# A change to a kernel

A Trainium2 kernel in raw Bass. Each change is traced through the code before it is run; then its result is given, and at the end why.

## The inputs

From the reference program:

~~~python
kernel_name = 'mk_gnn_resnorm_d2_gnn_r8_07e23e'
~~~

The reference program's inputs, by name, type and shape:

~~~text
x: float32 [6250, 128]
src: int32 [100000]
dst: int32 [100000]
edge_attr_16: float32 [100000, 16]
L0_gnn_Wl: float32 [3, 128, 128]
L0_gnn_bl: float32 [3, 128]
L0_gnn_Wr: float32 [3, 128, 128]
L1_gnn_Wf: float32 [128, 272]
L1_gnn_bf: float32 [128]
L1_gnn_Ws: float32 [128, 272]
L1_gnn_bs: float32 [128]
L1_gnn_bn_gamma: float32 [128]
L1_gnn_bn_beta: float32 [128]
L1_gnn_ln_gamma: float32 [128]
L1_gnn_ln_beta: float32 [128]
~~~

## The kernel

This version passes the check below. Parts that the changes do not touch are left out, as marked.

~~~python
import concourse.bass as bass
from concourse import mybir
from concourse.alu_op_type import AluOpType as ALU
from contextlib import ExitStack
P = 128
N = 6250
E = 100000
F = 128
ED = 16
NW = -(-N // P)
NP = NW * P
QT = 4
NT = -(-E // (P * QT)) * QT
EP = NT * P
# ... lines 15 to 17 left out
NS = -(-(NT + NW - 1) // UB) * UB
NG = NS // G
NC = -(-NS // P)
# ... lines 21 to 24 left out
FA = F + 1
NQ = NT // QT
RQ = 12
SU = RQ * QT
AHEAD = 10
OHS = 4
RC = 7
SPAN = 12
KT = 256
GT = 10
NGR = -(-KT // GT)
KP = NGR * GT
ROWS = 8 * 14
CH = NT // ROWS
NTG = NT - KT
QG = NTG // QT
QD = -(-NGR // QT)
QL = QG + QD
IT = 7
TURNS = NGR
DTURNS = 9
PT = 2
DP = NGR // PT
NI1, NI2 = TURNS * IT, DTURNS * IT
NI = NI1 + NI2
LEAD, LEAD2 = NI1 - (QG + NW - 1), NI2 - (DP + NW - 1)
NIC = 2
# ... lines 52 to 65 stand in the diff
WOVEN = PAIRS_OF_TURNS * 2 + 1
LOOK = 2
COUNTS_AT = [2] * 10 + [3, 3, 2, 2]
COUNTS_LAST = [2, 3, 3, 2, 4, 3, 3]
SPLITS_AT = [[0], [1, 2], [3, 4], [5], [6]]
FIRST_SLOTS = 6
EA_TURNS = 16
EA_C = EP * ED // P // EA_TURNS
EA_GROUPS = [(0, 0), (0, 1), (0, 2), (1, 0), (1, 1), (1, 2), (2, 0), (2, 1)]
PAD = 1 << 20
EPS = 1e-5
# ... lines 77 to 83 stand in the diff
    ACT = mybir.ActivationFunctionType
    X = mybir.AxisListType.X
    ctx = ExitStack()
    with ctx:
        def sb(name, shape, dt=f32):
# ... lines 89 to 93 left out
        def every_partition(row, n):
            return bass.AP(row.tensor, row.offset, [[0, P], [1, n]])
# ... lines 96 to 98 left out
        dst_sorted = dram("dst_sorted", (NT, P), i32)
# ... lines 100 to 109 left out
        dense_dram = dram("dense_dram", (NGR * P, FA))
        counts_dram = dram("counts_dram", (NGR * P, NW * P), bf16)
        shared = sb("shared", [P, NW * F + UB * 2 * F])
        x_sb = shared[:, 0:NW * F]
        acc = sb("acc", [P, NW * FA])
# ... lines 115 to 117 left out
        dlo = sb("dlo", [P, NC * P])
        regs = sb("regs", [1, 3 * NC * P], i32)
        q_regs = sb("q_regs", [1, 6 * NIC * P], i32)
        srcT_sb = sb("srcT_sb", [P, NT], i32)
# ... lines 122 to 125 left out
        iota = sb("iota", [P, P])
# ... lines 127 to 140 left out
        q_ring = shared[:, NW * F + UB * 2 * F - RC * QT * 2 * F:NW * F + UB * 2 * F]
        msg = shared[:, 0:SU * FA].rearrange("p (u f) -> p u f", f=FA)
        idx = sb("idx", [P, SU], i32)
        work = sb("work", [P, 9728])
        hr = work[:, 0:896].rearrange("p (u f) -> p u f", f=F)
        hT = work[:, 896:1792].rearrange("p (u f) -> p u f", f=F)
        def hr_of(it):
            return work[:, bass.ds(it % 2 * 6272, CW * F)].rearrange("p (u f) -> p u f", f=F)
        h_two = [work[:, k * 896:(k + 1) * 896].rearrange("p (u f) -> p u f", f=F) for k in range(2)]
        h_all = pq[:, 0:NW * F].rearrange("p (w f) -> p w f", f=F)
        Y_STAGE, Q_STAGE = 1792, 1792
        oh4 = work[:, 6328:6328 + OHS * QT * P].rearrange("p (h u f) -> p h u f", h=OHS, f=P)
        counts = work[:, 0:NW * P // 2].bitcast(bf16).rearrange("p (h r) -> p h r", r=P)
        dense_st = [work[:, 3136 + k * FA:3136 + (k + 1) * FA] for k in range(3)]
        dense_in = work[:, 0:NGR * FA]
# ... lines 156 to 162 stand in the diff
        part_sum, part_sq = work[:, 6400:6400 + P], work[:, 6528:6528 + P]
        x1c = work[:, 5376:6272].rearrange("p (u f) -> p u f", f=F)
        oh = work[:, 0:2048].rearrange("p (g t f) -> p g t f", g=GB, t=G)
        ohT = work[:, 2048:3072].rearrange("p (g t f) -> p g t f", g=2, t=G)
        pre = work[:, 3072:5120].rearrange("p (g t f) -> p g t f", g=2, t=G)
# ... lines 168 to 170 left out
        ea_sb = sb("ea_sb", [P, RC * QT * P], bf16)
        f_oh = sb("f_oh", [P, P])
        src_c = ea_sb[:, 0:2 * NTG].bitcast(i32)
        cell_cols = ea_sb[:, 2 * NTG:2 * NTG + 6 * KP].bitcast(f32).rearrange("p (v k) -> p v k", v=3)
        tile_slots = [work[:, 8376 + k * (SLOT_E // 2):8376 + (k + 1) * (SLOT_E // 2)].bitcast(bf16) for k in range(3)]
        tile_slots += [work[:, 5376 + k * (SLOT_E // 2):5376 + (k + 1) * (SLOT_E // 2)].bitcast(bf16) for k in range(2)]
        tile_slots.append(ea_sb[:, 2 * NTG + 6 * KP:2 * NTG + 6 * KP + SLOT_E])
        assert 8376 + 3 * (SLOT_E // 2) <= 9450 and 5376 + 2 * (SLOT_E // 2) <= 6328 and len(tile_slots) == CSLOT and 2 * NTG + 6 * KP + SLOT_E <= RC * QT * P and 3136 + 3 * FA <= EA_AT and NGR * FA <= EA_AT
        Y_AT = RQ * QT * FA
        assert Y_AT + (NW - IN_PQ) * YB // 2 <= NW * F + UB * 2 * F and IN_PQ * YB // 2 <= NW * F and IN_PQ % CW == 0
        yp_pq = pq[:, 0:IN_PQ * YB // 2].bitcast(bf16)
        yp_sh = shared[:, Y_AT:Y_AT + (NW - IN_PQ) * YB // 2].bitcast(bf16)
        def y_parts(w, n):
            a, w_ = (yp_pq, w) if w < IN_PQ else (yp_sh, w - IN_PQ)
            return a[:, w_ * YB:(w_ + n) * YB].rearrange("p (u f) -> p u f", f=YB)
        c_at = [0]
        def scratch(n, rows=ROWS, dt=f32):
            t_ = shared[0:rows, c_at[0]:c_at[0] + n]
            c_at[0] += n
            assert c_at[0] <= NW * F + UB * 2 * F
            return t_ if dt == f32 else t_.bitcast(dt)
        dn_i, sn_i = scratch(CH * P, dt=i32), scratch(CH * P, dt=i32)
        hi_i, lo_i = scratch(CH * P, dt=i32), scratch(CH * P, dt=i32)
        assert c_at[0] >= FIRST_SLOTS * QT * FA
        sn_f, dn_f = scratch(CH * P), scratch(CH * P)
        cell_n, lo_f = scratch(CH * P), scratch(CH * P)
        iota_n = scratch(NTG, P)
# ... lines 198 to 212 left out
        perms = [pq[0:ROWS, 2400 + k * (NTG + KP):2400 + (k + 1) * (NTG + KP)] for k in range(4)]
        perms += [work[0:ROWS, at_:at_ + NTG + KP] for at_ in (3584, 6328, 8320)]
        assert 2400 + 4 * (NTG + KP) <= NW * F
# ... lines 216 to 225 left out
        def two(t_, c, a, b):
            o = c % 2 * (2 * CW)
            return t_[:, o + (0 if a else CW):o + (2 * CW if b else CW)]
# ... lines 229 to 231 left out
        at = [0]
        def part(n, dt=f32):
            v = pq[:, at[0]:at[0] + n]
            at[0] += n
            return v if dt == f32 else v.bitcast(dt)
        d_nat = part(NT + 1, i32)
        d_f = part(NT + 1)
        junk = part(NT)
        edge_row = work[:, 4480:4480 + NT].bitcast(i32)
# ... lines 241 to 249 left out
        NB = NW + 1
# ... lines 251 to 283 left out
        ps = ctx.enter_context(nc.psum_tensor("ps", [P, 8, 512], f32))
# ... lines 285 to 310 left out
        s_ea = [sem(f"s_ea{g}") for g in range(RC)]
        s_load = [sem(f"s_load{q}") for q in range(RC)]
        s_piece = [sem(f"s_piece{p_}") for p_ in range(2)] + s_ea[RC - 2:RC]
# ... lines 314 to 349 left out
        def _(sp):
# ... lines 351 to 353 left out
            for name in FROM_ONE:
                sp.sem_inc(s[name], 3 if name == "counts_put" else 1)
# ... lines 356 to 374 left out
            with sp.If(unsorted > 0):
                sp.wait_ge(s["srcT_in"], 16)
                sp.wait_ge(s["nat_in"], 32)
                for p_, (from_dst, from_src, from_ea) in enumerate((
                        (dst, src, ea), (low_dst.rearrange("e o -> (e o)"), low_src.rearrange("e o -> (e o)"), low_ea))):
                    if p_:
                        sp.wait_ge(s["f_scattered"], NT * 48)
                    with sp.Fori(0, NT) as t:
                        sp.wait_ge(s["f_free"], t + (p_ * NT + 1))
# ... lines 384 to 388 left out
                sp.wait_ge(s["f_scattered"], 2 * NT * 48)
# ... lines 390 to 434 left out
            def sage_quads(layer):
                def quad(it, q, done):
# ... lines 437 to 445 left out
                    sp.wait_ge(s_quad[q], it * 64 + (layer * (QG // RQ) + 1) * 64)
                    sp.sem_inc(s["landed"], 1)
                def turn(it):
                    n = RQ if not isinstance(it, int) or it == 0 else RQ - AHEAD
                    first = it * RQ + (4 * NIC * P + AHEAD - RQ)
# ... lines 451 to 498 left out
            def give_indices(q, at):
                sp.dma_start(idx[:, q * QT:(q + 1) * QT], srcT_sb[:, bass.ds(at, QT)]).then_inc(s_load[q], 16)
            def give_edges(q, at):
                sp.dma_start(ea_sb[:, q * QT * P:(q + 1) * QT * P], ea_parts[:, bass.ds(at, QT * P)]).then_inc(s_ea[q], 16)
            def conv_quad(m, q, first, last):
                if not (first and q < 2):
                    sp.wait_ge(s_ea[(q - 2) % RC], (m if q < 2 else m + 1) * 16 + ea_given((q - 2) % RC))
                    sp.sem_inc(s["ea_landed"], 1)
                    sp.wait_ge(s_quad[(q - 2) % RC], (m if q < 2 else m + 1) * (QT * 16) + SAGE_LANDED)
# ... lines 508 to 535 left out
            for q in (RC - 2, RC - 1):
                sp.wait_ge(s_ea[q], NQ // RC * 16 + ea_given(q))
                sp.sem_inc(s["ea_landed"], 1)
                sp.wait_ge(s_quad[q], NQ // RC * QT * 16 + SAGE_LANDED)
# ... lines 540 to 555 left out
            sp.dma_start(out[last + nfull * P:N, :], hr[0:rest, nfull, :]).then_inc(s["o_written"], 16)
            sp.wait_ge(s["o_written"], 16 * (NCH + 1))
        @block.gpsimd
        def _(pool):
# ... lines 560 to 575 left out
            gp.affine_select(out=mask[:, :], in_=mask[:, :], compare_op=ALU.is_gt, fill=0.0,
                             base=N - (NW - 1) * P, pattern=[[0, P]], channel_multiplier=-1).then_inc(s["const"], 1)
# ... lines 578 to 582 left out
            with pool.If(unsorted > 0):
                for p_, (to_dst, to_src, to_ea) in enumerate(((low_dst, low_src, low_ea), (fb_dst, fb_src, fb_ea))):
                    with pool.Fori(0, NT) as t:
                        pool.wait_ge(s["f_pos"], t + (p_ * NT + 1))
# ... lines 587 to 591 left out
                        pool.wait_ge(s["f_scattered"], t * 48 + (p_ * NT + 1) * 48)
# ... lines 593 to 599 left out
            def sage_gathers(layer):
                def gathers(it, q):
                    pool.wait_ge(s_idx[q], it * 16 + index_given(q, layer * (QG // RQ) + 1))
# ... lines 603 to 609 left out
                if layer == 0:
                    first = FIRST_SLOTS * QT
                    pool.wait_ge(s["chosen"], 9)
                    gp.memset(msg[:, 0:first, F:FA], 1.0).then_inc(s["ones_col"], 1)
# ... lines 614 to 617 left out
                    gp.memset(msg[:, first:SU, F:FA], 1.0).then_inc(s["ones_col"], 1)
# ... lines 619 to 634 left out
            with pool.Fori(0, NQ // RC) as m:
                for q in range(RC):
                    pool.wait_ge(s_load[q], m * 16 + (GIVEN + (32 if q < FIRST_LOADS else 16)))
                    pool.wait_ge(s["slot_free"], m * RC + q + 1)
# ... lines 639 to 644 left out
        def _(pe):
# ... lines 646 to 680 left out
            with pe.If(unsorted > 0):
                for p_, bins in enumerate((P, NB)):
                    pe.wait_ge(s["cnt"], 2 + p_)
                    te.matmul(ps[:, 6, 0:bins], lhsT=ones[:, :], rhs=f_less[:, 0:bins], start=True, stop=True).then_inc(s["S"], 1)
                    with pe.Fori(0, NT) as t:
                        pe.wait_ge(s["f_onehot"], t + (p_ * NT + 1))
# ... lines 687 to 690 left out
            te.matmul(iota_ps, lhsT=ident[:, :], rhs=iota[:, :], start=True, stop=True).then_inc(s["tables_put"], 1)
# ... lines 692 to 702 left out
            for c in range(CH):
                te.matmul(ps[:, 6, 0:KP], lhsT=column(cell_n, c), rhs=perms[c][:, NTG:NTG + KP], start=c == 0, stop=c == CH - 1)
                last = te.matmul(ps[:, 7, 100:100 + KP], lhsT=column(lo_f, c), rhs=perms[c][:, NTG:NTG + KP], start=c == 0, stop=c == CH - 1)
# ... lines 706 to 745 left out
            def sage_sums(layer):
# ... lines 747 to 751 left out
                def load_turn(it):
                    pe.reg_load(t_regs, q_regs[0:1, bass.ds(it * IT, IT)])
                    pe.reg_load(g_regs, q_regs[0:1, bass.ds(it * IT + NIC * P, IT)])
                    for i in range(IT):
                        pe.reg_alu(q_needed[i], t_regs[i], 1, ALU.max)
                        if layer:
                            pe.reg_alu(q_needed[i], q_needed[i], layer * QG, ALU.add)
                    return [pe.snap(r, min_val=0, max_val=(RQ - 1) * QT * FA) for r in g_regs]
# ... lines 760 to 771 stand in the diff
                    pe.wait_ge(s["landed"], q_needed[i])
                    for u in range(QT):
                        last = te.matmul(ps[:, SUM_BANKS[i], 0:FA], lhsT=oh4[:, OH_SLOTS[i], u, :],
                                         rhs=shared[:, bass.ds(place + u * FA, FA)], start=u == 0, stop=u == QT - 1)
                    last.then_inc(s["summed"], 1)
                def multiply(it):
                    pe.wait_ge(s["counts_put"], it * (GT * 2) + (layer * KP + GT) * 2 + 3)
                    pe.wait_ge(s["reduced"], it + (layer * NGR + 1))
                    pe.wait_ge(s["y_split"], NCH)
                    for w in range(NW):
                        last = te.matmul(ps[:, DENSE_BANK, 0:YB - 1], lhsT=counts[:, w, :], rhs=y_parts(w, 1)[:, 0, 0:YB - 1],
                                         start=w == 0, stop=w == NW - 1)
                    last.then_inc(s["multiplied"], 1)
                def multiply_piece(it, p_):
                    pe.wait_ge(s_piece[p_], it * 16 + ((layer - 1) * NGR + layer * tails(p_) + 1) * 16)
                    if p_ == 0:
                        pe.wait_ge(s["reduced"], it + (layer * NGR + 1))
                    pe.wait_ge(s["y_split"], layer * NCH + -(-PIECES[p_][1] // CW))
                    for w in range(*PIECES[p_]):
                        last = te.matmul(ps[:, DENSE_BANK, 0:YB - 1], lhsT=counts[:, w, :], rhs=y_parts(w, 1)[:, 0, 0:YB - 1],
                                         start=w == 0, stop=w == NW - 1)
                    last.then_inc(s["counted"], 1)
                def load_pairs(turn):
                    pe.reg_load(d_regs, q_regs[0:1, bass.ds(turn * IT + (NIC * P + NI1), IT)])
                    return [pe.snap(r, min_val=0, max_val=(NGR - PT) * FA) for r in d_regs]
                def pair_item(turn, i, place):
                    pe.wait_ge(s["counts_put"], turn * IT + (pairs_added(layer) + i + 1 - sum_back(i)))
                    pe.wait_ge(s["cells"], turn * IT + (KP + layer * (NI2 + LOOK) + i + 1))
                    for u in range(PT):
                        last = te.matmul(ps[:, DENSE_BANK + SUM_BANKS[i], 0:FA], lhsT=oh_pair[:, SUM_BANKS[i], u, :],
                                         rhs=work[:, bass.ds(place + u * FA, FA)], start=u == 0, stop=u == PT - 1)
                    last.then_inc(s["multiplied"], 1)
                def pairs_ready():
                    pe.wait_ge(s["reduced"], (layer + 1) * NGR + 1)
                    pe.wait_ge(s_piece[0], (layer * (NGR + 1) + 1) * 16)
                def counts_before(m, position, counts_at):
                    for k in range(sum(counts_at[0:position]), sum(counts_at[0:position + 1])):
                        count(m * (3 * GT), k, k % CSLOT)
                if layer:
# ... lines 811 to 819 left out
                    for i in range(IT):
                        item(WOVEN - 1, i, places[i])
                        for group, p_ in {0: ((0, 0), (0, 1)), 1: ((0, 2), (0, 3)), 3: ((1, 0), (1, 1)), 4: ((1, 2), (1, 3))}.get(i, ()):
                            multiply_piece(NGR - 2 + group, p_)
                else:
                    with pe.Fori(0, PAIRS_OF_TURNS) as m:
                        for half_ in range(2):
                            places = load_turn(m * 2 + half_)
                            for i in range(IT):
                                counts_before(m, half_ * IT + i, COUNTS_AT)
# ... lines 830 to 853 left out
            def sage_layer(layer):
                sage_sums(layer)
                pe.wait_ge(s["added_items"], (layer + 1) * NI1 + OHS)
                pe.wait_ge(s["counts_put"], pairs_added(layer + 1))
# ... lines 858 to 896 left out
            pe.wait_ge(s["counts_put"], pairs_added(3))
# ... lines 898 to 1018 left out
        def _(act):
            sc = nc.scalar
            a3_ = acc[:, :].rearrange("p (w f) -> p w f", f=FA)
# ... lines 1022 to 1028 left out
            def first_copy(it):
# ... lines 1030 to 1032 left out
                sc.copy(y_staged(it % 2), ps_first(it % 2)[:, 0:CW, :]).then_inc(s["prod_act"], 2)
            def first_res_copy(it):
                act.wait_ge(s["r0"], it + 1)
                sc.copy(chunk(res, it, F), ps_first((NCH + it) % 2)[:, 0:CW, :]).then_inc(s["prod_dve"], 2)
# ... lines 1037 to 1051 left out
            def parts_stored(n):
                act.wait_ge(s["ea_written"], n * (16 * len(EA_GROUPS)) + 16 * (len(EA_GROUPS) + NGR))
# ... lines 1054 to 1060 left out
            def sage_counts(layer):
# ... lines 1062 to 1072 left out
                    act.wait_ge(s["permuted"], 4)
                elif layer == 1:
                    act.wait_ge(s["rowsf"], 1)
                for c in range(2):
                    read_y(c)
# ... lines 1078 to 1089 stand in the diff
                    alone(act)
                    act.dma_start(dense_dram[bass.ds(it * P, P), :], dense_st[slot]).then_inc(s["dense_sent"], 16)
                def attributes(it, half_, step):
                    if step == 0:
                        if not isinstance(it, int) or it > 0:
# ... lines 1095 to 1102 left out
                def store_counts(it):
                    act.wait_ge(s["counts_put"], it * (GT * 2) + (GT * 2 + 3))
                    alone(act)
                    act.dma_start(counts_dram[bass.ds(it * P, P), :], counts.rearrange("p h r -> p (h r)")).then_inc(s["ea_written"], 16)
                def load_piece(it, p_):
                    a, b = PIECES[p_]
                    act.dma_start(counts[:, a:b, :].rearrange("p h r -> p (h r)"), counts_dram[bass.ds(it * P, P), a * P:b * P])\
                        .then_inc(s_piece[p_], 16)
                def group(m, j):
# ... lines 1112 to 1115 left out
                    for k in range(GT):
                        evict(m * (3 * GT), j * GT + k, k)
# ... lines 1118 to 1122 left out
                def next_piece(g, p_):
                    act.wait_ge(s["counted"], g * len(PIECES) + (pieces_used(layer) + p_ + 1))
# ... lines 1125 to 1142 left out
                if layer == 0:
# ... lines 1144 to 1151 left out
                    act.wait_ge(s["multiplied"], NGR + 1)
                    act.wait_ge(s["ea_written"], NGR * 16)
                else:
                    act.wait_ge(s["ea_written"], NGR * 16)
# ... lines 1156 to 1174 left out
                    act.wait_ge(s["counted"], pieces_used(layer + 1))
                act.wait_ge(s["dense_sent"], (layer + 1) * (NGR * 16) + 1)
                alone(act)
                act.dma_start(dense_in.rearrange("p (u f) -> p u f", f=FA), dense_dram.rearrange("(u p) f -> p u f", p=P)).then_inc(s_piece[0], 16)
# ... lines 1179 to 1189 left out
            for layer in range(2):
# ... lines 1191 to 1198 left out
                for it in range(NCH):
# ... lines 1200 to 1204 left out
                    sc.copy(y_staged(it % 2, 0, 4), ps_first(it % 2)[:, 0:4, :]).then_inc(s["prod_act"], 2)
# ... lines 1206 to 1211 left out
            def inverse_deviation(k, n, ve_, rs_, used):
# ... lines 1213 to 1215 left out
                sc.activation(rs_[:, :], ve_[:, :], ACT.Ln).then_inc(s["rs_" + k], 1)
                act.wait_ge(s["rs_" + k], n * 2 + 1)
                sc.activation(rs_[:, :], rs_[:, :], ACT.Exp, scale=-0.5).then_inc(s["rs_" + k], 1)
# ... lines 1219 to 1230 left out
            def copy_x1(it):
                act.wait_ge(s["x1_p"], it * 4 + 1)
                for k, wins in enumerate(QUADS):
                    act.wait_ge(s["x1_tr"], it * 2 + k + 1 + 1)
                    sc.copy(hT[:, wins[0]:wins[-1] + 1, :], ps_tr[:, wins[0]:wins[-1] + 1, :]).then_inc(s["x1_copied"], 1)
# ... lines 1236 to 1253 left out
            def conv_step(j, slot):
                g = j - 2
                if ok(g):
# ... lines 1257 to 1260 left out
                    sc.activation(log_, pre[:, slot % 2, :, :], ACT.Abs).then_inc(s["absd"], 1)
                if ok(j - 3):
                    act.wait_ge(s["spd"], j - 3 + 2)
                    sc.activation(gates[:, :, 0:F], gates[:, :, 0:F], ACT.Exp, scale=-1.0).then_inc(s["sigd"], 1)
                if ok(g):
                    act.wait_ge(s["absd"], g + 1)
                    sc.activation(log_, log_, ACT.Exp, scale=-1.0).then_inc(s["expd"], 1)
# ... lines 1268 to 1270 left out
                    sc.activation(ps_log, log_, ACT.Ln, bias=1.0).then_inc(s["logd"], 1)
                if ok(j):
                    act.wait_ge(s["oh_tr"], j + 1)
                    act.wait_ge(s["pre_ready"], j + 3)
                    sc.copy(ohT[:, slot % 2, :, :], ps_ohT).then_inc(s["oh_copied"], 1)
# ... lines 1276 to 1287 left out
            sc.copy(ln_col[:, :], ps[:, 2, 0:2 * P:P]).then_inc(s["ln_put"], 1)
# ... lines 1289 to 1294 left out
            sc.activation(small[:, 1, :], small[:, 0, :], ACT.Ln).then_inc(s["bv_rs"], 1)
            act.wait_ge(s["bv_rs"], 1)
            sc.activation(small[:, 1, :], small[:, 1, :], ACT.Exp, scale=-0.5).then_inc(s["bv_rs"], 1)
# ... lines 1298 to 1320 left out
        def _(dve):
# ... lines 1322 to 1324 left out
            def link(ins):
                chain[0] += 1
                ins.then_inc(s["dve"], 1)
                dve.wait_ge(s["dve"], base_chain[0] + chain[0])
# ... lines 1329 to 1332 left out
            def row(r, a=0, b=NB):
# ... lines 1334 to 1347 left out
            v.tensor_scalar(first_below, w128[:, :], d_f[:, 0:1], None, ALU.is_gt).then_inc(s["compared"], 1)
            link(v.tensor_tensor(junk, d_f[:, 1:NT + 1], d_f[:, 0:NT], ALU.subtract))
            link(v.tensor_reduce(sch[:, TK, 0:1], junk, X, ALU.min))
            v.tensor_scalar(sch[:, S0, NB:NB + 1], sch[:, TK, 0:1], 0.0, None, ALU.is_lt).then_inc(s["cnt"], 1)
# ... lines 1352 to 1378 left out
            with dve.If(unsorted > 0):
                f0 = s["f_counted"]
                n_f = 0
                for p_, bins in enumerate((P, NB)):
# ... lines 1383 to 1398 left out
                    if p_:
                        v.tensor_copy(row(S_, 0, NB), ps[:, 6, 0:NB]).then_inc(f0, 1)
# ... lines 1401 to 1405 left out
                    with dve.Fori(0, NT) as t:
                        dve.wait_ge(s["fl"], t * 48 + (p_ * NT + 1) * 48)
# ... lines 1408 to 1415 left out
                        v.tensor_scalar(f_oh[:, 0:bins], iota[:, 0:bins], fcol[:, 1:2], None, ALU.is_equal)\
                            .then_inc(s["f_onehot"], 1)
                        dve.wait_ge(s["f_rank"], t + (p_ * NT + 1))
# ... lines 1419 to 1425 left out
            assert chain[0] == n_before
            def of_tile(t_):
                return t_.unsqueeze(2).to_broadcast([ROWS, CH, P])
# ... lines 1429 to 1441 left out
            link(v.tensor_scalar(t_fit, t_fit, float(SPAN), None, ALU.is_lt))
# ... lines 1443 to 1446 left out
            link(v.tensor_scalar(cell_n, cell_n, float(SPAN), None, ALU.mult))
# ... lines 1448 to 1452 left out
            v.scalar_tensor_tensor(out=t_sel, in0=t_incl, scalar=KT + 0.5, in1=t_fit, op0=ALU.is_lt, op1=ALU.mult)
            link(v.tensor_tensor(t_excl, t_incl, t_fit, ALU.subtract))
            link(v.tensor_scalar(t_excl, t_excl, float(KT), None, ALU.min))
# ... lines 1456 to 1461 left out
            for c in range(CH):
                v.tensor_scalar(perms[c][:, 0:NTG], iota_n[0:ROWS, :], t_pos[:, c:c + 1], None, ALU.is_equal)
                v.tensor_scalar(perms[c][:, NTG:NTG + KP], iota_n[0:ROWS, 0:KP], t_rank[:, c:c + 1], None, ALU.is_equal).then_inc(s["chosen"], 1)
            dve.wait_ge(s["permuted"], 2)
            link(v.tensor_copy(src_c.rearrange("p (h k) -> p h k", h=2), ps[:, 4:6, 0:NTG // 2]))
# ... lines 1467 to 1470 left out
            link(v.scalar_tensor_tensor(out=t_rem, in0=t_group, scalar=-float(GT), in1=t_rank, op0=ALU.mult, op1=ALU.add))
            for c in range(CH):
                v.tensor_scalar(row_is[:, c, :], row_div[0:ROWS, :], t_rem[:, c:c + 1], None, ALU.is_equal)
                for k, by in enumerate((t_sel, t_first, t_last)):
# ... lines 1475 to 1483 stand in the diff
            link(v.tensor_copy(row(T_W), schi[:, 1, 0:NB]))
            link(v.scalar_tensor_tensor(out=row(O_W), in0=row(T_W), scalar=-float(P), in1=row(S_), op0=ALU.mult, op1=ALU.add))
            for c in range(CH):
                for k, by in enumerate((t_excl, t_sel)):
                    last = v.tensor_scalar(before_is[:, c, k, :], sch[0:ROWS, T_W, 0:NB], t_id[:, c:c + 1], by[:, c:c + 1], ALU.is_equal, ALU.mult)
            link(last)
            dve.wait_ge(s["permuted"], 4)
            link(v.tensor_copy(dstT_sb[:, 0:NTG].rearrange("p (h k) -> p h k", h=2), ps[:, 4:6, 0:NTG // 2]))
# ... lines 1492 to 1497 left out
            v.tensor_copy(dstT_sb[:, NTG:NTG + 28], v_dst)
            link(v.tensor_tensor(less, v_dst.unsqueeze(1).to_broadcast([P, NB, 28]), w128[:, 0:NB].unsqueeze(2).to_broadcast([P, NB, 28]), ALU.is_lt))
            link(v.tensor_reduce(v_cnt, less, X, ALU.add))
            dve.wait_ge(s["permuted"], 6)
            link(v.scalar_tensor_tensor(out=row(S_G), in0=ps[:, 7, 100:150], scalar=-float(P), in1=row(S_), op0=ALU.mult, op1=ALU.add))
            link(v.tensor_tensor(row(O_W), row(O_W), ps[:, 7, 150:200], ALU.mult))
            link(v.tensor_tensor(row(S_G), row(S_G), row(O_W), ALU.subtract))
            step()
            def schedule(shift, n, k, S_):
                v.tensor_copy(schi[:, 0, 0:NB], row(S_))
                link(v.tensor_scalar(row(AF), row(S_), -1.0, None, ALU.add))
                v.tensor_copy(schi[:, 1, 0:NB], row(AF))
                link(v.memset(row(ONE), 1.0))
                link(v.tensor_single_scalar(schi[:, 2:4, 0:NB], schi[:, 0:2, 0:NB], shift, ALU.arith_shift_right))
                v.tensor_copy(row(AF), schi[:, 2, 0:NB])
                link(v.tensor_copy(row(BF), schi[:, 3, 0:NB]))
                link(v.tensor_tensor(row(NN, 0, NW), row(BF, 1, NB), row(AF, 0, NW), ALU.subtract))
                link(v.tensor_scalar(row(NN, 0, NW), row(NN, 0, NW), 1.0, 1.0, ALU.add, ALU.max))
                link(v.tensor_tensor_scan(row(C50, 1, NB), row(ONE, 0, NW), row(NN, 0, NW), 0.0, ALU.mult, ALU.add))
                link(v.tensor_tensor(row(D50), row(AF), row(C50), ALU.subtract))
                link(v.tensor_tensor(row(DD, 0, NW), row(D50, 1, NB), row(D50, 0, NW), ALU.subtract))
                link(v.tensor_tensor(cover[:, 0:n, :], row(C50, 1, NB).unsqueeze(1).to_broadcast([P, n, NW]),
                                     k[:, 0:n].unsqueeze(2).to_broadcast([P, n, NW]), ALU.is_le))
                v.tensor_reduce(sch[:, WK, 0:n], cover[:, 0:n, :], X, ALU.add)
                link(v.tensor_tensor(cover_d[:, 0:n, :], cover[:, 0:n, :],
                                     row(DD, 0, NW).unsqueeze(1).to_broadcast([P, n, NW]), ALU.mult))
# ... lines 1524 to 1528 left out
            def part_of(k, parts, tiles, first, lead):
                link(v.tensor_scalar(q_t, q_t, float(parts - 1), 0.0, ALU.min, ALU.max))
                v.tensor_scalar(mix[k][:, 0, :], q_t, 1.0, None, ALU.add)
                v.tensor_scalar(mix[k][:, 2, :], q_t, float(tiles), float(first), ALU.mult, ALU.add)
                v.scalar_tensor_tensor(out=mix[k][:, 3, :], in0=q_w, scalar=float(P), in1=lead, op0=ALU.mult, op1=ALU.add)
                v.tensor_scalar(mix[k][:, 4, :], q_w, float(NW - 1), float(FA), ALU.min, ALU.mult)
# ... lines 1535 to 1540 left out
                link(v.tensor_scalar(mix[k][:, 1, :], mix[k][:, 1, :], float(tiles * FA), None, ALU.mult))
            schedule(9, NIC, k_item, S_G)
            part_of(0, QG, QT, 0, k_lead[:, :])
            link(v.tensor_tensor(covers, kcol1[:, :].unsqueeze(2).to_broadcast([P, NIC, NW]),
                                 row(AF, 0, NW).unsqueeze(1).to_broadcast([P, NIC, NW]), ALU.subtract))
            link(v.tensor_tensor(covers, covers, row(NN, 0, NW).unsqueeze(1).to_broadcast([P, NIC, NW]), ALU.min))
# ... lines 1547 to 1550 left out
            link(v.tensor_copy(row(S_D), ps[:, 7, 200:200 + NB]))
# ... lines 1552 to 1555 left out
            part_of(1, DP, PT, NTG, k_lead[:, :])
            link(v.tensor_scalar(k_item[:, :], kcol[:, 0:NIC], float(NI1) - 0.5, None, ALU.is_gt))
# ... lines 1558 to 1567 left out
            link(v.tensor_tensor(covers, kcol1[:, :].unsqueeze(2).to_broadcast([P, NIC, NW]),
                                 row(AF, 0, NW).unsqueeze(1).to_broadcast([P, NIC, NW]), ALU.subtract))
            link(v.tensor_tensor(covers, covers, row(NN, 0, NW).unsqueeze(1).to_broadcast([P, NIC, NW]), ALU.min))
# ... lines 1571 to 1574 left out
            link(v.tensor_scalar(sch[:, TK, 0:NC], sch[:, TK, 0:NC], float(NT - 1), 0.0, ALU.min, ALU.max))
# ... lines 1576 to 1582 left out
            conv_turns = cover[:, 0:NC, 0:NQ // RC]
            link(v.tensor_tensor(conv_turns, conv_turn_at.unsqueeze(1).to_broadcast([P, NC, NQ // RC]),
                                 tabf[:, 2, :].unsqueeze(2).to_broadcast([P, NC, NQ // RC]), ALU.is_le))
            link(v.tensor_reduce(tabf[:, 1, :], conv_turns, X, ALU.add))
            v.scalar_tensor_tensor(out=tabf[:, 1, :], in0=tabf[:, 1, :], scalar=-float(RC * QT), in1=sch[:, TK, 0:NC],
# ... lines 1588 to 1594 left out
            dve.wait_ge(s["tables_put"], 3)
            link(v.tensor_copy(w_of[:, :], ps[:, 6, 0:NIC * P]))
            dve.wait_ge(s["tables_put"], 4)
            v.tensor_copy(tabT, ps[0:3 * NC, 5, P:2 * P]).then_inc(s["tabT"], 1)
            dve.wait_ge(s["r0"], NCH)
# ... lines 1600 to 1608 stand in the diff
            a_regs = [dve.alloc_register(f"dve_a{i}") for i in range(IT)]
            b_regs = [dve.alloc_register(f"dve_b{i}") for i in range(IT)]
            f_regs = [dve.alloc_register(f"dve_f{i}") for i in range(IT)]
            c_regs = [dve.alloc_register(f"dve_c{i}") for i in range(IT)]
            e_regs = [dve.alloc_register(f"dve_e{i}") for i in range(G)]
            quad_needed = dve.alloc_register("dve_q")
            def load_slots(g):
# ... lines 1616 to 1618 left out
                return [dve.snap(r, min_val=0, max_val=RC * QT - 1) for r in e_regs]
# ... lines 1620 to 1649 left out
            def onehots(layer, k, column, slot):
                v.scalar_tensor_tensor(out=oh4[:, slot, :, :], in0=(iota_ps if layer else iota[:, :]).unsqueeze(1).to_broadcast([P, QT, P]),
                                       scalar=w_of[:, bass.ds(k, 1)],
                                       in1=dstT_sb[:, bass.ds(column, QT)].unsqueeze(2).to_broadcast([P, QT, P]),
                                       op0=ALU.add, op1=ALU.is_equal).then_inc(s["onehots"], 1)
            def load_columns(first, n):
                dve.reg_load(c_regs[0:n], q_regs[0:1, bass.ds(first, n)])
                return [dve.snap(r, min_val=0, max_val=(QL - 1) * QT) for r in c_regs[0:n]]
            def build(layer, n, k, slot):
                t_ = tile_slots[slot]
# ... lines 1660 to 1671 stand in the diff
                else:
                    dve.wait_ge(s["permuted"], 7)
                alone(dve)
                for w in (0, IN_PQ):
                    v.memset(y_parts(w, IN_PQ if w == 0 else NW - IN_PQ)[:, :, 3 * F:3 * F + 1], 1.0)
            def split_y(layer, c):
                dve.wait_ge(s["y_in"], (layer * NCH + c + 1) * 16)
                if c == 0 and not layer:
                    v.memset(counts[:, :, GT * SPAN:P], 0.0)
# ... lines 1681 to 1687 left out
            def reduce_group(layer, it, slot):
                if layer:
                    dve.wait_ge(s["counted"], it * len(PIECES) + (pieces_used(layer) + len(PIECES)))
                else:
                    dve.wait_ge(s["multiplied"], it + 2)
                if layer:
                    dve.wait_ge(s["dense_sent"], it * 16 + ((layer * NGR - 2) * 16 + 1))
                elif not isinstance(it, int) or it > 2:
                    dve.wait_ge(s["dense_sent"], it * 16 - 31)
                v.tensor_copy(dense_st[slot][:, F:FA], ps[:, DENSE_BANK, 3 * F:3 * F + 1])
                v.tensor_reduce(dense_st[slot][:, 0:F], ps[:, DENSE_BANK, 0:3 * F].rearrange("p (k f) -> p f k", f=F), X, ALU.add)\
                    .then_inc(s["reduced"], 1)
            def load_turn(it):
                dve.reg_load(a_regs, q_regs[0:1, bass.ds(it * IT + 3 * NIC * P, IT)])
                sums = [dve.snap(r, min_val=0, max_val=(NW - 1) * FA) for r in a_regs]
                return sums, load_columns(it * IT + (2 * NIC * P + OHS - 1), IT)
            def add_item(layer, it, i, sums, columns):
                dve.wait_ge(s["summed"], it * IT + (layer * NI1 + i + 1))
                dve.wait_ge(s["added_items"], it * IT + (layer * NI1 + i + OHS))
                a = acc[:, bass.ds(sums[i], FA)]
                v.tensor_tensor(a, a, ps[:, SUM_BANKS[i], 0:FA], ALU.add).then_inc(s["added_items"], 1)
                onehots(layer, it * IT + (i + OHS - 1), columns[i], OH_SLOTS[(i + OHS - 1) % IT])
            def pair_onehots(layer, turn, i, column):
                slot = SUM_BANKS[i % IT]
                v.scalar_tensor_tensor(out=oh_pair[:, slot, :, :], in0=(iota_ps if layer else iota[:, :]).unsqueeze(1).to_broadcast([P, PT, P]),
                                       scalar=w_of[:, bass.ds(turn * IT + (NI1 + i), 1)],
                                       in1=dstT_sb[:, bass.ds(column, PT)].unsqueeze(2).to_broadcast([P, PT, P]),
                                       op0=ALU.add, op1=ALU.is_equal).then_inc(s["cells"], 1)
            def first_pairs(layer):
                if not layer:
                    dve.wait_ge(s["counted"], 2 * KP)
# ... lines 1719 to 1721 left out
            def load_pairs(turn):
                dve.reg_load(b_regs, q_regs[0:1, bass.ds(turn * IT + (3 * NIC * P + NI1), IT)])
                dve.reg_load(f_regs, q_regs[0:1, bass.ds(turn * IT + (2 * NIC * P + NI1 + LOOK), IT)])
                return ([dve.snap(r, min_val=0, max_val=(NW - 1) * FA) for r in b_regs],
                        [dve.snap(r, min_val=0, max_val=(QL - 1) * QT) for r in f_regs])
            def add_pair(layer, turn, i, sums, columns):
                dve.wait_ge(s["multiplied"], turn * IT + (NGR + 1 + layer * NI2 + i + 1))
                dve.wait_ge(s["counts_put"], turn * IT + (pairs_added(layer) + i))
                a = acc[:, bass.ds(sums[i], FA)]
                v.tensor_tensor(a, a, ps[:, DENSE_BANK + SUM_BANKS[i], 0:FA], ALU.add).then_inc(s["counts_put"], 1)
# ... lines 1732 to 1735 left out
            def counting_turns(m, first=False):
                for half_ in range(2):
                    it = m * 2 + half_
                    sums, columns = load_turn(it)
                    for i in range(IT):
                        at = half_ * IT + i
# ... lines 1742 to 1759 left out
            def pair_of_turns(layer, m):
                for half_ in range(2):
                    it = m * 2 + half_
                    sums, columns = load_turn(it)
                    for i in range(IT):
                        at = half_ * IT + i
# ... lines 1766 to 1775 left out
            def sage_adds(layer):
# ... lines 1777 to 1798 left out
                def both(b, residual=None):
                    sums, columns = load_turn(b + WOVEN)
                    p_sums, p_columns = load_pairs(b)
                    for i in range(IT):
                        dve.wait_ge(s["counts_put"], b * IT + (pairs_added(layer) + i))
# ... lines 1804 to 1814 left out
            def conv_columns():
# ... lines 1816 to 1821 left out
                v.tensor_copy(dlo[:, :], ps_rows[:, 0:NC, :].rearrange("p c e -> p (c e)")).then_inc(s["dlo_ready"], 1)
            def inverse_counts(layer):
                dve.wait_ge(s["added_items"], (layer + 1) * NI1 + OHS)
                dve.wait_ge(s["counts_put"], pairs_added(layer + 1))
# ... lines 1826 to 2010 left out
            v.tensor_scalar(small[:, 0, :], small[:, 3, :], 1.0 / N, EPS, ALU.mult, ALU.add).then_inc(s["bv_var"], 1)
# ... lines 2012 to 2084 left out
~~~

## The check

Each version is built for the chip and then run in the instruction-level simulator with its race detector on. The run must end, and the outputs must be finite and agree with the reference within bounds. A version can fail by a data race, a semaphore race, a deadlock, NaN or inf, wrong values, a read of memory that it has not written, or a refusal by the build. The simulator fills memory that was never written with NaN and refuses most reads of bytes that still belong to an earlier tile.

## Change 1, to the kernel above

~~~diff
--- before.py
+++ after.py
@@ -52,14 +52,15 @@
 OH_SLOTS = [0, 1, 2, 3, 0, 1, 2]
 SUM_BANKS = [0, 1, 2, 0, 1, 2, 1]
 DENSE_BANK, COUNT_BANKS = 3, ((4, 5), (6, 7))
-HI = (25, 24)
-CELLS = [h * SPAN for h in HI]
-OFFSET = 150
+HALF = (NW + 1) // 2
+CELLS = NW * SPAN
+MIDDLE, EXACT = CELLS // 2, 256
+FAR = CELLS - MIDDLE - EXACT
 BIG = 16384
 YB = 386
 IN_PQ = 28
 CSLOT = 6
-SLOT_E = P + sum(CELLS)
+SLOT_E = P + CELLS
 NS_ROWS = 84
 PIECES = [(0, 13), (13, 25), (25, 37), (37, 49)]
 PAIRS_OF_TURNS = (NGR - 2) // 3
@@ -77,7 +78,7 @@
 assert EP * ED == P * EA_TURNS * EA_C and EA_TURNS < TURNS and QG % RQ == 0 and NI + OHS <= NIC * P and QD <= RQ
 assert WOVEN + DTURNS == TURNS and PAIRS_OF_TURNS * 3 + 2 == NGR and PAIRS_OF_TURNS * 2 == EA_TURNS and NGR % PT == 0
 assert LEAD > 0 and LEAD2 > 0 and QG * QT + KT == NT and CH * ROWS == NT and NI1 % IT == 0 and TURNS % 2 == 0 and DTURNS > NCH
-assert NT - 1 - (N - 1) // SPAN >= KT and 3 * GT % CSLOT == 0 and sum(COUNTS_AT) == 3 * GT and sum(COUNTS_LAST) == 2 * GT and sum(HI) == NW and QD * QT + QG * QT <= NT
+assert NT - 1 - (N - 1) // SPAN >= KT and 3 * GT % CSLOT == 0 and sum(COUNTS_AT) == 3 * GT and sum(COUNTS_LAST) == 2 * GT and HALF * 2 == NW + 1 and HALF * SPAN <= 512 and 0 < FAR < 128 and QD * QT + QG * QT <= NT
 assert NW == CW * NCH and EP == P * NT
 def build_gnn(nc, x, xT, src, dst, srcT, ea, eaT, w0, bl, blT, w1, we, b1, bn, out):
     f32, i32, bf16 = mybir.dt.float32, mybir.dt.int32, mybir.dt.bfloat16
@@ -156,7 +157,7 @@
         oh_pair = work[:, 8376:8376 + 3 * PT * P].rearrange("p (h u f) -> p h u f", h=3, f=P)
         EA_AT = 3584
         y_again = [work[:, EA_AT + k * CW * F:EA_AT + (k + 1) * CW * F].rearrange("p (u f) -> p u f", f=F) for k in range(2)]
-        iota_c = work[:, 9450:9450 + CELLS[0] // 2].bitcast(bf16)
+        iota_c = dlo[:, 0:CELLS // 2].bitcast(bf16)
         tmp = work[:, 3584:4480].rearrange("p (u f) -> p u f", f=F)
         relu_T = work[:, 4480:5376].rearrange("p (u f) -> p u f", f=F)
         ident2 = work[:, 6272:6272 + P]
@@ -760,12 +761,11 @@
                 def count(n, k, slot):
                     t_ = tile_slots[slot]
                     pe.wait_ge(s["cells"], n + (layer * KP + k + 1))
-                    at = P
+                    pe.wait_ge(s["counts_put"], n * 2 + ((layer * KP + k) * 2 + 1))
                     for h in range(2):
-                        pe.wait_ge(s["counts_put"], n * 2 + ((layer * KP + k) * 2 + h))
-                        te.matmul(ps[:, COUNT_BANKS[k % 2][h], 0:CELLS[h]], lhsT=t_[:, 0:P], rhs=t_[:, at:at + CELLS[h]], start=True, stop=True)\
+                        at = P + h * (HALF - 1) * SPAN
+                        te.matmul(ps[:, COUNT_BANKS[k % 2][h], 0:HALF * SPAN], lhsT=t_[:, 0:P], rhs=t_[:, at:at + HALF * SPAN], start=True, stop=True)\
                             .then_inc(s["counted"], 1)
-                        at += CELLS[h]
                 def item(it, i, place):
                     pe.wait_ge(s["added_items"], it * IT + (layer * NI1 + i + OHS + 1 - sum_back(i)))
                     pe.wait_ge(s["onehots"], it * IT + (layer * (NI1 + OHS - 1) + i + 1))
@@ -1078,12 +1078,11 @@
                 if layer == 0:
                     act.wait_ge(s["y_split"], 1)
                 def evict(n, k, row):
-                    first = 0
-                    for h in range(2):
-                        act.wait_ge(s["counted"], n * 2 + ((layer * KP + k) * 2 + h + 1))
-                        sc.copy(counts[:, first:first + HI[h], row * SPAN:(row + 1) * SPAN],
-                                ps[:, COUNT_BANKS[k % 2][h], 0:CELLS[h]].rearrange("p (h r) -> p h r", r=SPAN)).then_inc(s["counts_put"], 1)
-                        first += HI[h]
+                    act.wait_ge(s["counted"], n * 2 + ((layer * KP + k) * 2 + 2))
+                    b0 = COUNT_BANKS[k % 2][0]
+                    both_halves = counts[:, 0:HALF, row * SPAN:(row + 1) * SPAN]
+                    both_halves = bass.AP(both_halves.tensor, both_halves.offset, [both_halves.ap[0], [(HALF - 1) * P, 2], [P, HALF], [1, SPAN]])
+                    sc.copy(both_halves, ps[:, b0:b0 + 2, 0:HALF * SPAN].rearrange("p b (h r) -> p b h r", r=SPAN)).then_inc(s["counts_put"], 2)
                 def send(it, slot):
                     act.wait_ge(s["reduced"], it + (layer * NGR + 2))
                     act.wait_ge(s["dense_sent"], it * 16 + (layer * NGR * 16 + 1))
@@ -1475,9 +1474,12 @@
                     last = v.tensor_scalar(group_is[:, c, k, :], iota[0:ROWS, 0:28], t_group[:, c:c + 1], by[:, c:c + 1], ALU.is_equal, ALU.mult)
             link(last)
             dve.wait_ge(s["permuted"], 3)
-            v.tensor_scalar(cell_cols[:, 0, :], ps[:, 6, 0:KP], -float(OFFSET), None, ALU.add)
-            v.tensor_scalar(cell_cols[:, 1, :], ps[:, 6, 0:KP], -float(CELLS[0] + OFFSET), None, ALU.add)
-            link(v.tensor_scalar(cell_cols[:, 2, :], ps[:, 7, 100:100 + KP], -float(OFFSET), None, ALU.add))
+            v.tensor_copy(cell_cols[:, 2, :], ps[:, 7, 100:100 + KP])
+            link(v.tensor_scalar(cell_cols[:, 0, :], ps[:, 6, 0:KP], -float(MIDDLE), None, ALU.add))
+            link(v.tensor_scalar(cell_cols[:, 1, :], cell_cols[:, 0, :], float(EXACT), -(EXACT + 0.5), ALU.is_gt, ALU.mult))
+            link(v.tensor_tensor(cell_cols[:, 1, :], cell_cols[:, 1, :], cell_cols[:, 0, :], ALU.add))
+            link(v.tensor_scalar(cell_cols[:, 0, :], cell_cols[:, 0, :], -float(EXACT), EXACT + 0.5, ALU.is_lt, ALU.mult))
+            link(v.tensor_tensor(cell_cols[:, 0, :], cell_cols[:, 0, :], cell_cols[:, 1, :], ALU.add))
             step()
             link(v.tensor_copy(schi[:, 0, 0:NB], row(S_)))
             link(v.tensor_single_scalar(schi[:, 1, 0:NB], schi[:, 0, 0:NB], 7, ALU.arith_shift_right))
@@ -1600,9 +1602,12 @@
             v.memset(acc[:, :], 0.0).then_inc(s["acc_clear"], 1)
             dve.wait_ge(s["tab_back"], 64)
             dve.wait_ge(s["acc_clear"], 1)
-            link(v.tensor_scalar(iota_c[:, 0:P], iota[:, :], -float(OFFSET), None, ALU.add))
-            v.tensor_scalar(iota_c[:, P:2 * P], iota[:, :], float(P - OFFSET), None, ALU.add)
-            link(v.tensor_scalar(iota_c[:, 2 * P:CELLS[0]], iota[:, 0:CELLS[0] - 2 * P], float(2 * P - OFFSET), None, ALU.add))
+            low = MIDDLE - EXACT
+            v.tensor_scalar(iota_c[:, 0:low], iota[:, 0:low], -(low - 0.5), None, ALU.add)
+            for c in range(low, MIDDLE + EXACT + 1, P):
+                n = min(P, MIDDLE + EXACT + 1 - c)
+                v.tensor_scalar(iota_c[:, c:c + n], iota[:, 0:n], float(c - MIDDLE), None, ALU.add)
+            link(v.tensor_scalar(iota_c[:, MIDDLE + EXACT + 1:CELLS], iota[:, 0:FAR - 1], 0.5, None, ALU.add))
             dve.wait_ge(s["loads"], LOADS * 16)
             w_regs = [dve.alloc_register("dve_w")]
             a3 = acc[:, :].rearrange("p (w f) -> p w f", f=FA)
@@ -1660,12 +1665,8 @@
                 if not isinstance(n, int) or layer * KP + n + k >= CSLOT:
                     dve.wait_ge(s["counted"], n * 2 + ((layer * KP + k - CSLOT) * 2 + 2))
                 col = n + k
-                v.tensor_scalar(t_[:, 0:P], iota_c[:, 0:P], cell_cols[:, 2, bass.ds(col, 1)], None, ALU.is_equal)
-                at = P
-                for h in range(2):
-                    last = v.tensor_scalar(t_[:, at:at + CELLS[h]], iota_c[:, 0:CELLS[h]], cell_cols[:, h, bass.ds(col, 1)], None, ALU.is_equal)
-                    at += CELLS[h]
-                last.then_inc(s["cells"], 1)
+                v.tensor_scalar(t_[:, 0:P], iota_c[:, MIDDLE:MIDDLE + P], cell_cols[:, 2, bass.ds(col, 1)], None, ALU.is_equal)
+                v.tensor_scalar(t_[:, P:SLOT_E], iota_c, cell_cols[:, 0, bass.ds(col, 1)], None, ALU.is_equal).then_inc(s["cells"], 1)
             def ready_to_split(layer):
                 if layer:
                     dve.wait_ge(s["res_kept"], layer * NCH * 2)
~~~

### Trace

1. The diff, in order.
- Constants: `HI`, the list `CELLS` and `OFFSET` go; `HALF`, scalar `CELLS`, `MIDDLE`, `EXACT`, `FAR` come; `SLOT_E` is rewritten.
- The assert takes `HALF` and `FAR`.
- `iota_c` moves from `work[:, 9450:...]` to `dlo`.
- PE `count`: one wait on `counts_put`, two matmuls of 300 columns into banks (4,5) or (6,7).
- ACT `evict`: one copy over two banks with a hand-built output pattern, incrementing `counts_put` by 2.
- DVE `cell_cols`: a new chain of six instructions.
- DVE `iota_c` fill: new pieces.
- DVE `build`: one comparison over all cells, using `cell_cols` row 0.

2. Numbers. `NW` = ceil(6250/128) = 49, `HALF` = 25, `CELLS` = 588, `MIDDLE` = 294, `FAR` = 588-294-256 = 38. The assert needs 25*2 = 50 = `NW+1`, 300 <= 512 and 0 < 38 < 128; all hold. `SLOT_E` = 716, formerly 128+300+288 = 716. The slot assert still gives 8376+3*358 = 9450, so no slot moves.

3. Is every value in `iota_c` right, and exact in bf16? `low` = 38. Positions 0..37 get c-37.5, that is -37.5..-0.5. The loop runs c = 38, 166, 294, 422, 550 with n = 128, 128, 128, 128, 1, and position c holds c-294, from -256 to 256. Positions 551..587 are 37 = `FAR - 1` elements, 0.5..36.5. Integers to 256 and halves below 64 need at most eight significant bits, so bf16 holds them all. The 588 values are distinct: negative halves, integers, positive halves. The pieces tile 0..588 with no gap.

4. Does `cell_cols` map a cell onto the same code? Row 0 becomes d = cell-294. Row 1 is (d > 256)*(-256.5), then plus d. Row 0 becomes (d + -256 is_lt ...) only if `-float(EXACT)` were added; the operators are `ALU.is_lt, ALU.mult`, so it is (d < -256)*256.5, then plus row 1.
- Cell 0: d = -294, result -37.5, position 0. Cell 37: d = -257, result -0.5, position 37.
- Cell 38: -256, position 38. Cell 294: 0. Cell 550: 256, position 550.
- Cell 551: d = 257, result 0.5, position 551. Cell 587: 36.5, position 587.

Cells outside the range: 588 gives 37.5 and -1 gives -38.5; anything further out is also a half-integer of magnitude beyond the table, so it matches nothing. The mapping is one to one.

5. Is that chain ordered? Row 2's `tensor_copy` is unlinked, but nothing in the chain reads row 2. Each of the next five is wrapped in `link`, which waits on `s["dve"]` before the next instruction, so the same-engine read-after-write that the Trainium skill warns of on VectorE is covered. Each instruction has at most one PSUM input. All reads of banks 6 and 7 still precede `step()`. The last three instructions touch only `cell_cols`, fp32 in place at equal addresses.

6. Row one-hot: `t_[:, 0:P]` compares `iota_c[:, 294:422]`, which is 0..127, with row 2, now the raw low part. The old pair carried -150 on both sides; the match is the same. The cell one-hot writes `t_[:, P:SLOT_E]`, 588 wide, against 588 entries of `iota_c`. The scalar operand is fp32 [P,1]. `cells` is still incremented once per build, on the last instruction.

7. Is `dlo` free while `iota_c` lives there? It needs 294 fp32 columns. `NS >= 784+48 = 832`, so `NC >= 7` and `dlo` has at least 896 columns: it fits. The fill is on DVE after `dve.wait_ge(s["acc_clear"], 1)` and ends with `link`, so its data have landed before any build. The only printed write of `dlo` besides is `v.tensor_copy(dlo[:, :], ...)` in `conv_columns`, on DVE. PE's `if layer:` branch multiplies loaded pieces with `multiply_piece`, and ACT reloads them with `load_piece`; `counts_before` is printed only in the `else` branch, so counting builds belong to layer 0. The call of `conv_columns` is left out; it fills a conv table and raises `dlo_ready`, and no printed line places it inside layer 0. An earlier reader of `dlo` does not appear either.

8. Does the single wait in `count` protect the banks? `counts_put` starts at 3 through SP's `sem_inc`. After evict of items 0..j it is 3+2(j+1). Item k reuses the banks of item k-2, needing 3+2(k-1) = 2k+1. The line asks `n * 2 + ((layer * KP + k) * 2 + 1)`: k=0 needs 1, k=1 needs 3, both met by SP's increment alone; k=2 needs 5, meaning evict 0 is done; k=259 needs 519, meaning evict 257 is done. While ACT reads banks 4 and 5, PE can write only 6 and 7. No bank is shared, so no PSUM collision.

9. Does `evict` wait long enough? `counted` >= 2k+2 is both matmuls of item k; PE matmuls complete in program order, as the Trainium skill's TensorE page has it. `build` waits on the same numbering, `(k - CSLOT) * 2 + 2`, unchanged.

10. Can the merged waits close a cycle? Formerly the first half of item k could start one increment earlier, but the second half, next on the same queue, already waited for 2k+1. Evict k-2's own wait is only for `counted` 2(k-2)+2, from matmuls earlier on PE. No cycle appears.

11. Other waiters on `counts_put`: `store_counts` asks it*20+23 and `multiply` the same, which equals 3+20(it+1); all values after whole evicts are odd, so steps of 2 land on them. Totals stay 3+2*KP, so `pairs_added` bases keep. An ACT increment of 2 also appears as `.then_inc(s["prod_act"], 2)`.

12. Operands of the matmuls: h=0 reads 128..428, h=1 begins at 128+24*12 = 416 and ends at 716. Output 300 fp32 columns, in one bank, `start=True`. Every column ACT reads is written.

13. The output pattern: [partition], [24*128, 2], [128, 25], [1, 12], from offset row*12. Half 0 covers windows 0..24, half 1 windows 24..48; the last element is 48*128+row*12+11, inside 49*128. The input is [512,2],[12,25],[1,12], of equal shape. Steps stay within a partition row, dim 0 is the partition step, and there are three free dims. Does window 24, written twice, matter? Cells 288..299 are columns 288..299 of bank b0 and 0..11 of bank b0+1, from the same lhsT and the same rhs columns, so both writes carry equal integers, exact in bf16 up to 128.

14. Does the rebuilt AP keep bf16? `counts` is a bitcast view of fp32 `work`. An access pattern carries its dtype in the tensor handle, so `both_halves.tensor` with its own offset and `ap[0]` stays in bf16 units. The bitcast's inner working is not printed; this is the residual doubt. A read of two PSUM banks by one instruction is allowed on trn2, as the Trainium skill's advanced page states.

15. Weighing. Table, mapping, waits and counts all close. The riskiest new access is `iota_c` inside `dlo`, closed by the fill's `link` and by counting being confined to the `else` branch of layer 0; next is the hand-built pattern, closed by equal values in window 24. The forecast is that the version passes.

Verdict before the run: it passes the check (chance of passing: 83 in 100).

### Result

The version was refused by the build.

~~~text
AssertionError: TensorCopy output 0 (work): the access pattern [[19456, 128], [3072, 2], [128, 25], [1, 12]] ([step, count] pairs, steps in elements) names some elements more than once. No semaphore wait can go between two writes of one instruction, and bass does not define which of them stays (an accumulating DMA loses additions). Name each element once, or split the instruction into several, each waiting for the one before to complete.
  line 1190, in _: sage_counts(layer)
  line 1144, in sage_counts: group(0, j)
  line 1116, in group: evict(m * (3 * GT), j * GT + k, k)
  line 1085, in evict: sc.copy(both_halves, ps[:, b0:b0 + 2, 0:HALF * SPAN].rearrange("p b (h r) -> p b h r", r=SPAN)).then_inc(s["counts_put"], 2)
~~~

## Trying a fix

The build refuses the output pattern of `sc.copy(both_halves, ...)` in `evict`. Its half step is 3072 = 24*128 and its window dim is 25 windows of step 128, so half 0 ends on window 24 and half 1 starts there: twelve elements are named twice. Step 13 saw this and excused it by equal values, but the rule counts names, not values. The change's hand-built `bass.AP` set it off. The repair must give 49 windows a pattern naming each element once, still in one copy. Windows split unevenly over two banks; the 12 cells of a window split evenly. So each bank takes 6 cells of every window, 49*6 = 294 columns, within the 300 already used. `build` lays the one-hot out in that order.

~~~diff
--- before.py
+++ after.py
@@ -53,5 +53,5 @@
 SUM_BANKS = [0, 1, 2, 0, 1, 2, 1]
 DENSE_BANK, COUNT_BANKS = 3, ((4, 5), (6, 7))
-HALF = (NW + 1) // 2
+HALF = SPAN // 2
 CELLS = NW * SPAN
 MIDDLE, EXACT = CELLS // 2, 256
@@ -79,5 +79,5 @@
 assert WOVEN + DTURNS == TURNS and PAIRS_OF_TURNS * 3 + 2 == NGR and PAIRS_OF_TURNS * 2 == EA_TURNS and NGR % PT == 0
 assert LEAD > 0 and LEAD2 > 0 and QG * QT + KT == NT and CH * ROWS == NT and NI1 % IT == 0 and TURNS % 2 == 0 and DTURNS > NCH
-assert NT - 1 - (N - 1) // SPAN >= KT and 3 * GT % CSLOT == 0 and sum(COUNTS_AT) == 3 * GT and sum(COUNTS_LAST) == 2 * GT and HALF * 2 == NW + 1 and HALF * SPAN <= 512 and 0 < FAR < 128 and QD * QT + QG * QT <= NT
+assert NT - 1 - (N - 1) // SPAN >= KT and 3 * GT % CSLOT == 0 and sum(COUNTS_AT) == 3 * GT and sum(COUNTS_LAST) == 2 * GT and HALF * 2 == SPAN and NW * HALF <= 512 and 0 < FAR < 128 and QD * QT + QG * QT <= NT
 assert NW == CW * NCH and EP == P * NT
 def build_gnn(nc, x, xT, src, dst, srcT, ea, eaT, w0, bl, blT, w1, we, b1, bn, out):
@@ -764,6 +764,6 @@
                     pe.wait_ge(s["counts_put"], n * 2 + ((layer * KP + k) * 2 + 1))
                     for h in range(2):
-                        at = P + h * (HALF - 1) * SPAN
-                        te.matmul(ps[:, COUNT_BANKS[k % 2][h], 0:HALF * SPAN], lhsT=t_[:, 0:P], rhs=t_[:, at:at + HALF * SPAN], start=True, stop=True)\
+                        at = P + h * NW * HALF
+                        te.matmul(ps[:, COUNT_BANKS[k % 2][h], 0:NW * HALF], lhsT=t_[:, 0:P], rhs=t_[:, at:at + NW * HALF], start=True, stop=True)\
                             .then_inc(s["counted"], 1)
                 def item(it, i, place):
@@ -1081,7 +1081,6 @@
                     act.wait_ge(s["counted"], n * 2 + ((layer * KP + k) * 2 + 2))
                     b0 = COUNT_BANKS[k % 2][0]
-                    both_halves = counts[:, 0:HALF, row * SPAN:(row + 1) * SPAN]
-                    both_halves = bass.AP(both_halves.tensor, both_halves.offset, [both_halves.ap[0], [(HALF - 1) * P, 2], [P, HALF], [1, SPAN]])
-                    sc.copy(both_halves, ps[:, b0:b0 + 2, 0:HALF * SPAN].rearrange("p b (h r) -> p b h r", r=SPAN)).then_inc(s["counts_put"], 2)
+                    both_halves = counts[:, :, row * SPAN:(row + 1) * SPAN].rearrange("p h (b r) -> p b h r", r=HALF)
+                    sc.copy(both_halves, ps[:, b0:b0 + 2, 0:NW * HALF].rearrange("p b (h r) -> p b h r", r=HALF)).then_inc(s["counts_put"], 2)
                 def send(it, slot):
                     act.wait_ge(s["reduced"], it + (layer * NGR + 2))
@@ -1667,5 +1666,6 @@
                 col = n + k
                 v.tensor_scalar(t_[:, 0:P], iota_c[:, MIDDLE:MIDDLE + P], cell_cols[:, 2, bass.ds(col, 1)], None, ALU.is_equal)
-                v.tensor_scalar(t_[:, P:SLOT_E], iota_c, cell_cols[:, 0, bass.ds(col, 1)], None, ALU.is_equal).then_inc(s["cells"], 1)
+                v.tensor_scalar(t_[:, P:SLOT_E].rearrange("p (b h r) -> p b h r", b=2, r=HALF), iota_c.rearrange("p (h b r) -> p b h r", b=2, r=HALF),
+                                cell_cols[:, 0, bass.ds(col, 1)], None, ALU.is_equal).then_inc(s["cells"], 1)
             def ready_to_split(layer):
                 if layer:
~~~

The output becomes steps 6, 128, 1 with counts 2, 49, 6: all 588 elements, each once. Bank b, column 6w+r holds cell 12w+6b+r in `count` and `evict` alike; slot size, semaphore counts and banks stay. New are three free dims in the comparison's operands, which the build may dislike. The refusal came before any simulation, so `iota_c` in `dlo` remains untested, with the left-out use of `dlo` the chief doubt. Passing is likely, not sure. Chance of passing: 77 in 100.

The patched version passed the check.

The run confirms that the patched version builds and passes the simulator's check; it was not run on a chip. The patch cures the fault: each element gets one name, while one copy and one comparison over the cells per item remain. The waits are unchanged, so no order is added. Given up are contiguous cell order in the one-hot and the shared window 24 in `count`'s two reads. No run tested the hunks separately.

## Why change 1 failed

The message decides the case by its own rule: one instruction may name each output element once. For this copy the builder's check is the source. Before the change, `evict` copied each half by itself into 25 and 24 disjoint windows, one instruction each, so no element had two names.

On a chip. The build refuses this version, so no program exists and nothing reaches a chip.

The trace in hindsight. Step 13 noticed the overlap and dismissed it with "both writes carry equal integers". That assumed that equal values make a repeated name legal within one instruction, and no printed line permitted it. The dims inside the outer step span 24*128 + 12 = 3084 elements, more than the step `(HALF - 1) * P` = 3072, and 3072 is the start of window 24, which showed the fault before the run.

Step 15 repeated the error: "closed by equal values in window 24".

Step 14's doubt is settled by the message: the row step is twice the 9728 columns of `work`, so the pattern kept bf16 units.

The build stopped before the waits, the bank reuse, the code table and `iota_c` in `dlo` could run. The patched version keeps them and passed, with the cells laid out differently over the banks.

To carry over. When one instruction writes through a pattern of several dims, sort those of count above one by step and check that each step is at least the span of the dims with smaller steps. That is enough for one name per element; where it fails, count the names. Equal values in an overlap do not make the pattern acceptable to this builder.
